# Rescheduling of operand preparation, norms and row-scale work across the token-block loop, with GpSimd term building split into smaller instructions

A Trainium2 kernel in raw Bass, reviewed for correctness before it was run.

## The reference

~~~python
import numpy as np
import jax
import jax.numpy as jnp
def _softmax(x, axis=-1):
    return jax.nn.softmax(x, axis=axis)
def _gelu(x):
    return jax.nn.gelu(x, approximate=True)
def _silu(x):
    return jax.nn.silu(x)
def _sigmoid(x):
    return jax.nn.sigmoid(x)
def _layernorm(x, axis=-1, eps=1e-05):
    m = jnp.mean(x, axis=axis, keepdims=True)
    v = jnp.var(x, axis=axis, keepdims=True)
    return (x - m) / jnp.sqrt(v + eps)
def _scatter_add(tgt, idx, src, axis=0):
    return tgt.at[idx].add(src)
def _segment_sum(src, seg, n):
    return jax.ops.segment_sum(src, seg, n)
kernel_name = 'mk_cond_seq_d1_seqx_r2_8b4419'
def setup_inputs(seed: int=0):
    np.random.seed(seed)
    _w = jnp.asarray
    def _rec_inputs():
        import jax
        import jax.numpy as jnp
        _rk = jax.random.key(seed)
        x = -0.0003929 + 0.9999 * jax.random.normal(jax.random.fold_in(_rk, 1), (4, 1024, 512), jnp.float32)
        _lenS = 1024 - jax.random.randint(jax.random.fold_in(_rk, 7), (4,), 0, max(1, 1024 // 4) + 1, jnp.int32)
        _lenS2 = 1024 - jax.random.randint(jax.random.fold_in(_rk, 8), (4,), 0, max(1, 1024 // 4) + 1, jnp.int32)
        cond_256 = -0.0209273 + 1.04763 * jax.random.normal(jax.random.fold_in(_rk, 11), (4, 128), jnp.float32)
        return (x, cond_256)
    x, cond_256 = _rec_inputs()
    def _L0_cond_setup():
        import jax, jax.numpy as jnp
        import numpy as np
        EPS = 1e-06
        def act_quant(x):
            scale = 127.0 / jnp.clip(jnp.max(jnp.abs(x), axis=-1, keepdims=True), 1e-05, None)
            return jnp.clip(jnp.round(x * scale), -128.0, 127.0) / scale
        def weight_quant(w):
            scale = 1.0 / jnp.clip(jnp.mean(jnp.abs(w)), 1e-05, None)
            return jnp.clip(jnp.round(w * scale), -1.0, 1.0) / scale
        key = jax.random.key(seed)
        k0, k1, k2, k3, k4 = jax.random.split(key, 5)
        B, S, D, FF, C = (4, 2048, 512, 2048, 128)
        return {'x': jax.random.normal(k0, (B, S, D), jnp.float32), 'cond': jax.random.normal(k1, (B, C), jnp.float32), 'norm_w': jax.random.normal(k2, (D, C), jnp.float32) * 0.02, 'up_w': jax.random.normal(k3, (2 * FF, D), jnp.float32) * 0.02, 'down_w': jax.random.normal(k4, (D, FF), jnp.float32) * 0.02}
    _L0_cond_all = _L0_cond_setup()
    _L0_cond_in = {k: v for k, v in _L0_cond_all.items() if k in ('norm_w', 'up_w', 'down_w')}
    del _L0_cond_all
    return {'x': x, 'cond_256': cond_256, 'L0_cond_norm_w': _L0_cond_in['norm_w'], 'L0_cond_up_w': _L0_cond_in['up_w'], 'L0_cond_down_w': _L0_cond_in['down_w']}
def reference(x, cond_256, L0_cond_norm_w, L0_cond_up_w, L0_cond_down_w):
    import jax
    import jax.numpy as jnp
    def _L0_cond_ref(x, cond, norm_w, up_w, down_w):
        import jax, jax.numpy as jnp
        import numpy as np
        EPS = 1e-06
        def act_quant(x):
            scale = 127.0 / jnp.clip(jnp.max(jnp.abs(x), axis=-1, keepdims=True), 1e-05, None)
            return jnp.clip(jnp.round(x * scale), -128.0, 127.0) / scale
        def weight_quant(w):
            scale = 1.0 / jnp.clip(jnp.mean(jnp.abs(w)), 1e-05, None)
            return jnp.clip(jnp.round(w * scale), -1.0, 1.0) / scale
        scale = cond @ norm_w.T + 1.0
        ms = jnp.mean(x * x, axis=-1, keepdims=True)
        h = x * (scale[:, None, :] * jax.lax.rsqrt(ms + EPS))
        u = h @ up_w.T
        val, gate = jnp.split(u, 2, axis=-1)
        h = val * jax.nn.gelu(gate, approximate=False)
        hq = h + jax.lax.stop_gradient(act_quant(h) - h)
        wq = down_w + jax.lax.stop_gradient(weight_quant(down_w) - down_w)
        y = hq @ wq.T
        return y + x
    x = _L0_cond_ref(x, cond_256, L0_cond_norm_w, L0_cond_up_w, L0_cond_down_w)
    return x
_drawn_inputs = setup_inputs
def setup_inputs(seed=0):
    import zlib
    import numpy as np
    out = dict(_drawn_inputs(seed))
    spreads = {}
    factors = {}
    for name, (base, spread) in spreads.items():
        noise = np.random.default_rng([zlib.crc32(name.encode()), seed]).standard_normal(out[name].shape)
        drawn = base * np.exp(spread * noise) if base else spread * noise
        out[name] = jnp.asarray(drawn.astype(out[name].dtype))
    for name, factor in factors.items():
        out[name] = (out[name] * factor).astype(out[name].dtype)
    return out
~~~

## The kernel before

This version passed the check below.

Parts that the change does not touch are left out, as marked.

~~~python
import math
from contextlib import ExitStack
import concourse.bass as bass
from concourse import mybir
P = 128
Q = 32
ALU = mybir.AluOpType
ACT = mybir.ActivationFunctionType
F32 = mybir.dt.float32
I32 = mybir.dt.int32
FP16 = mybir.dt.float16
BF16 = mybir.dt.bfloat16
FP8 = mybir.dt.float8e4
AX = mybir.AxisListType
ROUND = 1.5 * 2.0 ** 23
EXPONENT = 0x7F800000
RSQRT_SEED = 0x5F3759DF
W_TOP = 2.0 ** 14
X_TOP = 2.0 ** 8
EPS = 1e-6
QMAX = 127.0
STEP16 = 2.0 ** -24
CLIP = 1e-5
# ... lines 24 to 26 left out
NOP = 7
# ... lines 28 to 36 left out
):
    T, D = x_rows.shape
    NB, _, cols = x_cols.shape
    C, B = cond_t.shape
    J = up_t.shape[0]
    KT = D // P
    TB = T // NB
    HB = TB // 2
    TT = TB // P
    WJ = 2 * KT * P
    WO = NOP * 2 * P
    WA = 4 * 2 * P
    WS = 4 * 2 * P
    WL = WA + WS
    PAD = 2 * P
    XO = NOP * 2 * HB
    PER_B = NB // B
    DC = WJ // D
    ND = J // DC
    NJ = NB * J
    LS = 4
    RS = 4
    NV = 3
    NG = 2
# ... lines 61 to 63 left out
    SUM_AT = (20, 21, 22, 23, 24, 25, 26, 27, 28, 30, 31, 32, 33, 36, 37, 38)
    SUM_PLACE = (2, 3, 0, 1) * 4
    SUM_AHEAD = (2, 2, 1) + (2,) * 10 + (4, 4, 4)
# ... lines 67 to 70 left out
    def sevens(n):
        return n - 2 * J
    def made(c):
        if c < 2:
            return (XB11, XB12, XB21, XB22)
        return (XB11, XT1, XT2, XT3, XB21, XB22, XN4)
    def made_before(c):
        return sum(len(made(k)) for k in range(c))
    def made_at(c, k):
        return made_before(c) + made(c).index(k) + 1
    Q_ORDER = [*range(2, J), 0, 1]
    Q_AT = {j: k for k, j in enumerate(Q_ORDER)}
    Q_FIRST = 3
    Q_COUNT = (2,) * 8
    D_AT = 10
    LOAD_DOWN_AT = (10, 10, 11, 11, 11, 12, 12, 14, 15, 16, 17, 17, 18, 18, 18, 19)
    LOW_DOWN_AT = (12, 13, 14, 15, 15, 16, 16, 16, 17, 17, 18, 18, 18, 19, 19, 20)
    NR = 7
    RS_DRAM = 4
    V_FIRST = 2
    def h_home(b, j):
        return J + j if j < 2 and b % 2 == 1 else j
    D_SEVEN = range(2, NB - 1)
    D_START = 11
    HD = D // 2
    NK = J // 2
    K_ORDER = [*range(1, NK), 0]
    PAIR = ((0, 2), (1, 3))
    def d_index(b):
        return b - D_SEVEN[0]
    def d_pairs(b):
        return 2 if b < NB - 2 else 1
    def d_chunk(n, since):
# ... lines 104 to 109 left out
    with ExitStack() as ctx:
        def sb(name, shape, dt):
            return ctx.enter_context(nc.sbuf_tensor(name, shape, dt))
        def sem(name):
            return ctx.enter_context(nc.semaphore(name))
        rs_dram = nc.dram_tensor("rs_dram", [NB, P * TT], F32, kind="Internal").ap()
        lo_dram = nc.dram_tensor("w_lo_dram", [J, P, WL], FP16, kind="Internal").ap()
# ... lines 117 to 183 left out
        ps_v = ctx.enter_context(nc.psum_tensor("ps_v", [P, NV, TB], F32))
        ps_g = ctx.enter_context(nc.psum_tensor("ps_g", [P, NG, TB], F32))
        ps_y = ctx.enter_context(nc.psum_tensor("ps_y", [P, 2, TB], F32))
        ps_m = ctx.enter_context(nc.psum_tensor("ps_m", [P, TB], F32))
# ... lines 188 to 268 left out
        y_done = sem("y_done")
        RS_STEPS = 11
        PEAK_STEPS = 11
        def by_vector(b):
            return V_FIRST <= b < NB - 1
        def scaled_before(b):
            return sum(1 for k in range(b) if not by_vector(k))
        def dequants(b):
            return sum(TT if by_vector(k) else 1 for k in range(b + 1))
        def spread_rs_at(c):
            return {1: 6, 2: J - 1}.get(c, (c - 1) * J)
        def rsqrt_at(c):
            return {1: 5, 2: 14, 3: J + 14, 4: 2 * J + 13}.get(c, (c - 2) * J + 11)
        def rs_away(c):
            return 1 if c == RS_DRAM else 2
        def squares_at(c, i):
            return {1: 1, 2: 9, 3: J - 1, 4: 2 * J + 9}.get(c, (c - 2) * J + 6) + i
        def xs_tile(c, i):
            return (c - 2) * TT + i - 2
        def y_tile(c, i):
            return c * TT + i
        def operand(k):
            return {
                XB11: xt[:, 0:2, 0:HB],
                XB12: xt[:, 0:2, HB:TB],
                XT1: ta[:],
                XT2: tb[:],
                XT3: xt[:, 0:2, HB:TB],
                XB21: xt[:, 2:4, 0:HB],
                XB22: xt[:, 2:4, HB:TB],
                XN4: ta[:],
            }[k]
        def x_part(parts, c, k):
# ... lines 302 to 323 left out
        def _(sp):
# ... lines 325 to 361 left out
            def load_xs(c, i):
# ... lines 363 to 365 left out
                if c > RS_DRAM and i < 2:
                    sp.wait_ge(xn_ready, c * KT)
                if c == 4 and i < 2:
                    stored, count = sum_store(J - 2 + t % 2)
# ... lines 370 to 374 left out
            def load_rs(c):
                sp.wait_ge(rs_stored, 16 * (c - RS_DRAM + 1))
                sp.dma_start(xs[:, 0, :], rs_dram[c].unsqueeze(0).to_broadcast([P, P * TT])).then_inc(rs_loaded, 16)
            def load_late(k):
# ... lines 379 to 495 left out
        def _(pe):
            met = set()
            def product(n, op, xop, bank, half, start=False):
                b, j = divmod(n, J)
                if (b, xop) not in met:
# ... lines 501 to 511 left out
                return last
            def plain(n, op, xops, bank, start=False):
                b, j = divmod(n, J)
                for xop in xops:
# ... lines 516 to 548 left out
            def direct_second(n):
                if n >= 1:
                    plain(n, OA12, (XB21, XB22), ps_g[:, n % NG, :]).then_inc(gate_ready, 1)
                    plain(n, OA22, (XB21, XB22), ps_v[:, n % NV, :]).then_inc(val_ready, 1)
                else:
                    product(n, OA12, XB21, ps_g[:, n % NG, :], 0)
                    product(n, OA22, XB21, ps_v[:, n % NV, :], 0)
                    product(n, OA12, XB22, ps_g[:, n % NG, :], 1).then_inc(gate_ready, 1)
                    product(n, OA22, XB22, ps_v[:, n % NV, :], 1).then_inc(val_ready, 1)
            def first_pair(n):
                pe.wait_ge(lo_loaded[n % LS], 16 * ((n - J) // LS + 1))
# ... lines 560 to 564 left out
                product(n, OA11, XB11, bank, 0, start=True)
                product(n, OS1, XT1, bank, 1).then_inc(pair_ready, 1)
            def second(n):
                pe.wait_ge(pair_copied, 2 * (sevens(n) + 1))
                product(n, OS2, XT2, ps_v[:, n % NV, :], 0).then_inc(u2_ready, 1)
            def third(n):
                pe.wait_ge(g_seeded, sevens(n) + 1)
                product(n, OS3, XT3, ps_v[:, n % NV, :], 0).then_inc(u3_ready, 1)
            def gates(n):
                bank = ps_g[:, n % NG, :]
                product(n, OA12, XB21, bank, 0)
                product(n, OS4, XB22, bank, 1).then_inc(gate_ready, 1)
            def fourth(n):
                pe.wait_ge(v2_ready, sevens(n) + 1)
                product(n, OA22, XN4, ps_v[:, n % NV, :], 0).then_inc(val_ready, 1)
            def turn(k, column):
                return pe.transpose(ps_y[:, 1, k * P:(k + 1) * P], column.to_broadcast([P, P]), ident[:])
# ... lines 582 to 590 left out
            def spread_rs(c):
                pe.wait_ge(rs_ready, c + 1)
                if c >= 1:
                    pe.wait_ge(xn_ready, c * KT)
                if c >= 3:
                    pe.wait_ge(q_ready, (c - 2) * J)
# ... lines 597 to 599 left out
            def turn_max(b):
                pe.wait_ge(h_max_ready, (b + 1) * J)
                pe.wait_ge(xn_ready, min(b + 3, RS_DRAM) * KT)
                pe.wait_ge(q_ready, b * J)
                for i in range(TT):
                    last = pe.transpose(ps_m[:, i * P:(i + 1) * P], h_max[:, i * P:(i + 1) * P], ident[:])
                last.then_inc(max_rows, 1)
            def spread_scale(b):
# ... lines 608 to 610 left out
                last.then_inc(scale_rows, 1)
            def down(b, i, part=range(J)):
                r = y_row(b, i)
                if i == 0:
# ... lines 615 to 617 left out
                if y_tile(b, i) >= 2:
                    pe.wait_ge(y_done, y_tile(b, i) - 1)
                for j in part:
                    last = pe.matmul(ps_y[:, i % 2, :], q[:, j * TB + r * P:j * TB + (r + 1) * P],
                                     dw[:, j * D:(j + 1) * D], start=(j == 0), stop=(j == J - 1))
                if part[-1] == J - 1:
                    last.then_inc(y_ready, 1)
            def d_product(to, left, right, start=False):
                for k in range(NK):
                    last = pe.matmul(to, left[:, k, :], right[:, k, :], start=start and k == 0, stop=k == NK - 1,
                                     skip_group_check=True)
                return last
            def d_low(half):
                return ps_y[:, 0, half * HD:(half + 1) * HD]
            def d_high(half):
                return ps_y[:, 1, half * HD:(half + 1) * HD]
            def d_pair(b, p):
                x = d_index(b)
                if x == 0 and p == 0:
                    pe.wait_ge(dt_step, 4)
                pe.wait_ge(ds_step, 3 * NK * (x + 1))
                pe.wait_ge(y_done, b * TT + 2 * p)
                d_product(d_low(0), q_parts[:, :, 0, 0, p, :], d_b[:, :, 0, 0, :], start=True)
                d_product(d_low(1), d_s1[:, p], d_t[:, 0]).then_inc(dp_ready, 1)
            def d_second(b, p):
                pe.wait_ge(dp_copied, 2 * (2 * d_index(b) + p + 1))
                d_product(d_low(0), d_s2[:, p], d_t[:, 1]).then_inc(du2_ready, 1)
            def d_third(b, p):
                pe.wait_ge(dg_seeded, 2 * d_index(b) + p + 1)
                d_product(d_low(0), q_parts[:, :, 0, 1, p, :], d_t[:, 2]).then_inc(du3_ready, 1)
            def d_gates(b, p):
                d_product(d_high(0), q_parts[:, :, 1, 0, p, :], d_b[:, :, 1, 0, :])
                pe.wait_ge(ds4_ready, 2 * d_index(b) + p + 1)
                d_product(d_high(1), q_parts[:, :, 0, 0, p, :], d_b[:, :, 1, 1, :]).then_inc(y_ready, 1)
            def d_fourth(b, p):
                pe.wait_ge(dv2_ready, 2 * d_index(b) + p + 1)
                d_product(d_low(0), q_parts[:, :, 1, 1, p, :], d_t[:, 3]).then_inc(y_ready, 1)
            pe.wait_ge(consts_loaded, 32)
            for kt in range(KT):
                last = pe.matmul(ps_y[:, 0, kt * B:(kt + 1) * B], norm_sb[:, kt * P:(kt + 1) * P], cond_sb,
                                 start=True, stop=True)
            last.then_inc(cs_matmul, 1)
            pe.wait_ge(ident_ready, 3)
            pe.wait_ge(cs_peak, 1)
            turn(2, peak[:, 2:3]).then_inc(cs_rows, 1)
# ... lines 663 to 668 left out
            keep_busy(12)
            pe.wait_ge(xn_ready, 1)
            keep_busy(10)
            pe.wait_ge(xn_ready, 2)
            keep_busy(10)
            pe.wait_ge(x_hi_ready, 1)
# ... lines 675 to 745 left out
        def _(act):
# ... lines 747 to 753 left out
            def d_copies(b, p):
                act.wait_ge(dp_ready, 2 * d_index(b) + p + 1)
                act.copy(ps_y[:, 1, 0:HD], ps_y[:, 0, 0:HD]).then_inc(dp_copied, 1)
                act.copy(d_copy[p], ps_y[:, 0, HD:D]).then_inc(dp_copied, 1)
# ... lines 758 to 788 left out
            def order_rs(c):
                act.wait_ge(rs_loaded, 16 * (c - RS_DRAM + 1))
                act.copy(xs[:, 1, :].rearrange("p (i q) -> p i q", i=TT),
                         xs[:, 0, :].rearrange("p (q i) -> p i q", i=TT)).then_inc(rs_rows, 1)
            def high(c, k):
                if k in (XB11, XB12):
                    act.wait_ge(xn_ready, c * KT + 2)
                elif k in (XB21, XB22):
                    act.wait_ge(xn_ready, c * KT + 4)
                else:
                    act.wait_ge(t_ready, (c - 2) * 4 + {XT1: 1, XT2: 2, XT3: 3, XN4: 4}[k])
                if c >= 2:
                    act.wait_ge(val_ready, (c - 1) * J)
# ... lines 802 to 812 left out
            def sum_high(k):
                act.wait_ge(s_step, 4 * (k + 1))
                act.wait_ge(val_ready, J + min(k + 2, J))
                act.activation(w_hi[:, wb(k) + WA - PAD:wb(k) + WO].rearrange("p (a n) -> p a n", a=2), sum_raw(k), ACT.Copy,
                               scale=w_scale[:, k:k + 1]).then_inc(ws_hi_ready, 1)
# ... lines 818 to 823 left out
            def low_down(k):
                act.wait_ge(d_pass, 2 * k + 2)
                act.activation(dw[:, k * D:(k + 1) * D], down_raw[k % NR], ACT.Copy, bias=-ROUND,
                               saturate=False).then_inc(dw_ready, 1)
            square(0, 0)
            square(0, 1)
# ... lines 830 to 837 left out
            for n in range(NJ + 2):
# ... lines 839 to 853 left out
                    gelu(n - 1)
                if b == 0:
                    if j == 9:
                        high(1, XB11)
                        high(1, XB12)
                    if j == 10:
                        high(1, XB21)
                        high(1, XB22)
                for k in range(J):
                    if n == SUM_AT[k]:
                        sum_high(k)
                if 1 <= b < NB - 1:
                    if j == 2:
                        high(b + 1, XB11)
                        high(b + 1, XT1)
                    if j == (2 if b < 3 else 5):
                        high(b + 1, XT2)
                    if j == (2 if b < 3 else 8):
                        high(b + 1, XT3)
                    if j == (3 if b < 3 else 9):
                        high(b + 1, XB21)
                        high(b + 1, XB22)
                    if j == (3 if b < 3 else 11):
                        high(b + 1, XN4)
                for c in range(1, NB):
                    for i in range(TT):
                        if n == squares_at(c, i):
                            square(c, i)
                for c in range(RS_DRAM, NB):
                    if n == rsqrt_at(c) + rs_away(c) + 2:
                        order_rs(c)
                if 2 <= n < 2 + ND:
                    sum_down(n - 2)
                for k in range(J):
                    if n == LOW_DOWN_AT[k]:
                        low_down(k)
        @block.gpsimd
        def _(pool):
            pool.memset(ident[:], 0.0).then_inc(ident_ready, 1)
            pool.wait_ge(ident_ready, 1)
            pool.affine_select(out=ident[:], in_=ident[:], compare_op=ALU.not_equal, fill=1.0, base=0,
                               pattern=[[-1, P]], channel_multiplier=1).then_inc(ident_ready, 1)
            pool.wait_ge(ident_ready, 2)
            pool.tensor_copy(ident_top, ident[:]).then_inc(ident_ready, 1)
            def sum_weights(k):
# ... lines 899 to 901 left out
                pool.wait_ge(s_step, 4 * k + 1)
                pool.tensor_tensor(a21, a11, a21, ALU.subtract).then_inc(s_step, 1)
                pool.wait_ge(s_step, 4 * k + 2)
                pool.tensor_tensor(a11, a22, a11, ALU.subtract).then_inc(s_step, 1)
                pool.wait_ge(s_step, 4 * k + 3)
                pool.tensor_tensor(a12, a12, a11, ALU.subtract).then_inc(s_step, 1)
            def weight_clamp(j):
                pool.wait_ge(w_peak, j + 1)
                if j >= 2:
                    pool.wait_ge(w_rows, j - 1)
                pool.tensor_scalar(peak_top[:, j % 2:j % 2 + 1], peak[:, j % 2:j % 2 + 1], 2.0 ** -100, 2.0 ** 110,
                                   ALU.max, ALU.min).then_inc(w_clamped, 1)
            def weight_unscale(j):
                pool.wait_ge(w_scaled, j + 1)
# ... lines 916 to 921 left out
            def quantize_down(k):
                part = down_raw[k % NR]
                pool.wait_ge(down_loaded[k % NR], (k // NR + 1) * 16)
                pool.tensor_scalar(part, part, d_scale[:], ROUND, ALU.mult, ALU.add).then_inc(d_pass, 1)
                pool.wait_ge(d_pass, 2 * k + 1)
                pool.tensor_scalar(part, part, ROUND + 1.0, ROUND - 1.0, ALU.min, ALU.max).then_inc(d_pass, 1)
            def low_first(k):
                pool.wait_ge(x_hi_ready, made_at(0, k))
                pool.wait_ge(x_lo_ready, made_at(0, k) - 1)
                pool.tensor_tensor(x_part(x_lo, 0, k), operand(k), x_part(x_hi, 0, k),
                                   ALU.subtract).then_inc(x_lo_ready, 1)
            weight_clamp(0)
            weight_unscale(0)
            low_first(XB12)
            weight_clamp(1)
            low_first(XB22)
            for n in range(J):
                if n + 1 < J:
                    weight_unscale(n + 1)
                if n + 2 < J:
                    weight_clamp(n + 2)
                if n == D_AT + 1:
                    pool.wait_ge(d_scale_ready, 1)
                if D_AT + 1 <= n:
                    quantize_down(n - D_AT - 1)
            for k in range(J - D_AT - 1, J):
                quantize_down(k)
            for k in range(J):
                sum_weights(k)
            def down_terms():
                b11, b12, b21, b22 = [d_b[:, :, i // 2, i % 2, :] for i in range(4)]
                pool.wait_ge(ws_ready, J)
                pool.tensor_tensor(d_t[:, 0], b12, b11, ALU.subtract, saturate=False).then_inc(dt_step, 1)
                pool.wait_ge(dt_step, 1)
                pool.tensor_tensor(d_t[:, 1], b22, d_t[:, 0], ALU.subtract, saturate=False).then_inc(dt_step, 1)
                pool.tensor_tensor(d_t[:, 2], b22, b12, ALU.subtract, saturate=False).then_inc(dt_step, 1)
                pool.wait_ge(dt_step, 2)
                pool.tensor_tensor(d_t[:, 3], b21, d_t[:, 1], ALU.subtract, saturate=False).then_inc(dt_step, 1)
            def sum_tokens(b, k):
                x = d_index(b)
                base = 3 * (NK * x + K_ORDER.index(k))
                r = d_pairs(b)
                a11, a21, a22 = [q_parts[:, k, o, half, 0:r] for o, half in ((0, 0), (0, 1), (1, 1))]
                pool.wait_ge(q_ready, b * J + Q_AT[2 * k + 1] + 1)
                if x >= 1:
                    pool.wait_ge(dv2_ready, 2 * x)
                pool.tensor_tensor(d_s1[:, 0:r, k, :], a21, a22, ALU.add).then_inc(ds_step, 1)
                pool.wait_ge(ds_step, base + 1)
                pool.tensor_tensor(a21, a11, a21, ALU.subtract).then_inc(ds_step, 1)
                pool.tensor_tensor(d_s2[:, 0:r, k, :], d_s1[:, 0:r, k, :], a11, ALU.subtract).then_inc(ds_step, 1)
            def sum_last(b, p):
                x = d_index(b)
                pool.wait_ge(dp_ready, 2 * x + p + 1)
                pool.wait_ge(ds_step, 3 * NK * (x + 1))
                pool.tensor_tensor(q_parts[:, :, 0, 0, p, :], q_parts[:, :, 1, 0, p, :], d_s2[:, p],
                                   ALU.subtract).then_inc(ds4_ready, 1)
            down_terms()
            for b in D_SEVEN:
                for k in K_ORDER:
                    sum_tokens(b, k)
                for p in range(d_pairs(b)):
                    sum_last(b, p)
        @block.vector
        def _(dve):
            def power_of_two(slot, step, count, top, scale):
                a, p = peak_all[:, slot:slot + 1], p2[:, slot:slot + 1]
                dve.wait_ge(step, count)
                dve.tensor_scalar(p.bitcast(I32), a.bitcast(I32), EXPONENT, None, ALU.bitwise_and).then_inc(step, 1)
# ... lines 990 to 1000 left out
            def weight_low(j):
# ... lines 1002 to 1006 left out
                dve.scalar_tensor_tensor(out=w_lo[:, (j % LS) * WL:(j % LS) * WL + WA], in0=raw[j % RS],
                                         scalar=w_scale[:, j:j + 1], in1=w_hi[:, wb(j) - PAD:wb(j) - PAD + WA],
                                         op0=ALU.mult, op1=ALU.subtract).then_inc(w_ready, 1)
            def sum_low(k):
                dve.wait_ge(ws_hi_ready, k + 1)
# ... lines 1012 to 1015 left out
                dve.scalar_tensor_tensor(out=sum_tile(k).rearrange("p (a n) -> p a n", a=2), in0=sum_raw(k),
                                         scalar=w_scale[:, k:k + 1],
                                         in1=w_hi[:, wb(k) + WA - PAD:wb(k) + WO].rearrange("p (a n) -> p a n", a=2),
                                         op0=ALU.mult, op1=ALU.subtract).then_inc(ws_ready, 1)
            def rsqrt(c):
                base = c * RS_STEPS
# ... lines 1022 to 1027 left out
                dve.tensor_scalar(ms[:], sumsq[:], 1.0 / D, EPS, ALU.mult, ALU.add).then_inc(rs_step, 1)
                dve.wait_ge(rs_step, base + 1)
                dve.tensor_scalar(rs_t[:].bitcast(I32), ms[:].bitcast(I32), 1, None,
                                  ALU.logical_shift_right).then_inc(rs_step, 1)
                dve.wait_ge(rs_step, base + 2)
                dve.tensor_scalar(rs[:].bitcast(I32), rs_t[:].bitcast(I32), -1.0, float(RSQRT_SEED),
                                  ALU.mult, ALU.add).then_inc(rs_step, 1)
                dve.wait_ge(rs_step, base + 3)
                for k in range(3):
                    dve.tensor_tensor(rs_t[:], rs[:], rs[:], ALU.mult).then_inc(rs_step, 1)
                    dve.wait_ge(rs_step, base + 3 * k + 4)
                    dve.scalar_tensor_tensor(out=rs_t[:], in0=rs_t[:], scalar=-0.5, in1=ms[:],
                                             op0=ALU.mult, op1=ALU.mult).then_inc(rs_step, 1)
                    dve.wait_ge(rs_step, base + 3 * k + 5)
                    last = dve.scalar_tensor_tensor(out=rs[:], in0=rs_t[:], scalar=1.5, in1=rs[:],
                                                    op0=ALU.add, op1=ALU.mult)
                    if k < 2:
                        last.then_inc(rs_step, 1)
                        dve.wait_ge(rs_step, base + 3 * k + 6)
                    else:
                        last.then_inc(rs_ready, 1)
            def norm(c, kt):
                dve.wait_ge(rs_rows, c + 1)
                dve.wait_ge(xt_loaded, (c + 1) * 16)
                at = kt * B + c // PER_B
                rows = ps_m[:] if c < RS_DRAM else xs[:, 1, :]
                dve.scalar_tensor_tensor(out=xt[:, kt, :], in0=xt[:, kt, :], scalar=cs[:, at:at + 1], in1=rows,
                                         op0=ALU.mult, op1=ALU.mult).then_inc(xn_ready, 1)
            def difference(c, k):
                before = (c - 2) * 4
                if k == XT1:
                    dve.wait_ge(xn_ready, c * KT + 2)
                    if by_vector(c - 2):
                        dve.wait_ge(peak_step, (c - 2 - V_FIRST) * PEAK_STEPS + 1)
                    dve.tensor_tensor(ta[:], xt[:, 0:2, HB:TB], xt[:, 0:2, 0:HB], ALU.subtract).then_inc(t_ready, 1)
                elif k == XT2:
                    dve.wait_ge(xn_ready, c * KT + 4)
                    dve.wait_ge(t_ready, before + 1)
                    if by_vector(c - 2):
                        dve.wait_ge(scale_rows, c - 1)
                    dve.tensor_tensor(tb[:], xt[:, 2:4, HB:TB], ta[:], ALU.subtract).then_inc(t_ready, 1)
                elif k == XT3:
                    dve.wait_ge(t_ready, before + 1)
                    dve.tensor_tensor(xt[:, 0:2, HB:TB], xt[:, 2:4, HB:TB], xt[:, 0:2, HB:TB],
                                      ALU.subtract).then_inc(t_ready, 1)
                else:
                    dve.wait_ge(t_ready, before + 2)
                    dve.wait_ge(x_lo_ready, made_at(c, XT1))
                    dve.tensor_tensor(ta[:], xt[:, 2:4, 0:HB], tb[:], ALU.subtract).then_inc(t_ready, 1)
            def low(c, k):
                dve.wait_ge(x_hi_ready, made_at(c, k))
                if (c, k) == (0, XB21):
                    dve.wait_ge(x_lo_ready, made_at(0, XB12))
                dve.tensor_tensor(x_part(x_lo, c, k), operand(k), x_part(x_hi, c, k),
                                  ALU.subtract).then_inc(x_lo_ready, 1)
            def seed_gate(n):
                dve.wait_ge(u2_ready, sevens(n) + 1)
# ... lines 1085 to 1108 left out
                    dve.tensor_copy(h_max[:], g[:, n % 3, :]).then_inc(h_max_ready, 1)
                else:
                    dve.wait_ge(h_max_ready, n)
                    dve.tensor_tensor(h_max[:], g[:, n % 3, :], h_max[:], ALU.max).then_inc(h_max_ready, 1)
            def turn_peaks(b):
                dve.wait_ge(h_max_ready, (b + 1) * J)
                dve.wait_ge(x_hi_ready, made_before(b + 1))
                dve.wait_ge(x_lo_ready, made_before(b + 1))
                dve.transpose(turned, h_max[:]).then_inc(max_rows, 1)
                dve.wait_ge(max_rows, b + 1)
                dve.tensor_reduce(peak_rows[:, 0, :], turned.rearrange("p (t n) -> p t n", n=Q), AX.X,
                                  ALU.max).then_inc(peak_step, 1)
            def spread_peaks(b):
                base = (b - V_FIRST) * PEAK_STEPS
                dve.wait_ge(peak_step, base + 1)
                for k in range(1, TT):
                    dve.tensor_copy(peak_rows[0:Q, k, :], peak_rows[k * Q:(k + 1) * Q, 0, :]).then_inc(peak_step, 1)
                dve.wait_ge(peak_step, base + 4)
                dve.wait_ge(dequant_ready, dequants(b - 1))
                dve.tensor_reduce(row_peak[0:Q, :], peak_rows[0:Q].rearrange("p k t -> p t k"), AX.X,
                                  ALU.max).then_inc(peak_step, 1)
                dve.wait_ge(peak_step, base + 5)
                dve.tensor_scalar(row_peak[0:Q, :], row_peak[0:Q, :], CLIP * STEP16, None, ALU.max).then_inc(peak_step, 1)
                dve.wait_ge(peak_step, base + 6)
                dve.reciprocal(row_inv, row_peak[0:Q, :]).then_inc(peak_step, 1)
                dve.wait_ge(peak_step, base + 7)
                dve.wait_ge(scale_rows, b)
                dve.tensor_scalar(scale_all[0:Q, :], row_inv, QMAX * STEP16, None, ALU.mult).then_inc(peak_step, 1)
                dve.wait_ge(peak_step, base + 8)
                for k in range(1, TT):
                    dve.tensor_copy(scale_all[k * Q:(k + 1) * Q, :], scale_all[0:Q, :]).then_inc(peak_step, 1)
                dve.wait_ge(peak_step, base + 11)
                dve.wait_ge(xn_ready, min(b + 3, NB) * KT)
                dve.wait_ge(q_ready, b * J)
                dve.transpose(ps_m[:], scale_all.unsqueeze(2).to_broadcast([P, TB // Q, Q])).then_inc(scale_rows, 1)
            def row_scales(b):
                base = 3 * scaled_before(b)
                dve.wait_ge(max_rows, b + 1)
                dve.tensor_reduce(row_max, ps_m[:].rearrange("p (i n) -> p i n", i=TT), AX.X,
                                  ALU.max).then_inc(row_step, 1)
                dve.wait_ge(row_step, base + 1)
                dve.tensor_scalar(row_max, row_max, CLIP * STEP16, None, ALU.max).then_inc(row_step, 1)
                dve.wait_ge(row_step, base + 2)
                dve.reciprocal(row_rec, row_max).then_inc(row_step, 1)
                dve.wait_ge(row_step, base + 3)
                dve.tensor_scalar(row_scale, row_rec, QMAX * STEP16, None, ALU.mult).then_inc(scale_ready, 1)
            def row_dequant(b):
# ... lines 1156 to 1185 left out
            def d_seed(b, p):
                dve.wait_ge(du2_ready, 2 * d_index(b) + p + 1)
                dve.tensor_tensor(ps_y[:, 1, HD:D], ps_y[:, 0, 0:HD], d_copy[p], ALU.add).then_inc(dg_seeded, 1)
            def d_second_low(b, p):
                dve.wait_ge(du3_ready, 2 * d_index(b) + p + 1)
                dve.tensor_tensor(ps_y[:, 0, HD:D], ps_y[:, 0, 0:HD], d_copy[p], ALU.add).then_inc(dv2_ready, 1)
            dve.wait_ge(cs_matmul, 1)
            dve.tensor_scalar(cs_raw, ps_y[:, 0, 0:KT * B], 1.0, None, ALU.add).then_inc(cs_step, 1)
            dve.wait_ge(cs_step, 1)
            dve.tensor_reduce(peak[:, 2:3], cs_raw, AX.X, ALU.max, apply_absolute_value=True).then_inc(cs_peak, 1)
# ... lines 1196 to 1198 left out
            dve.tensor_scalar(peak_all[:, 2:3], peak_all[:, 2:3], 2.0 ** -100, 2.0 ** 110, ALU.max,
                              ALU.min).then_inc(cs_step, 1)
            power_of_two(2, cs_step, 3, X_TOP, cs_scale[:]).then_inc(cs_scaled, 1)
            dve.tensor_scalar(cs_unscale[:], p2[:, 2:3], 1.0 / (W_TOP * X_TOP), None, ALU.mult).then_inc(cs_step, 1)
# ... lines 1203 to 1220 left out
            for n in range(NJ + 2):
# ... lines 1222 to 1258 left out
                for c, p in d_chunk(n, 3):
                    residual(c, 2 * p, ps_y[:, 1, :])
                if n < NJ and in_seven(n):
                    seed_gate(n)
                for c, p in d_chunk(n, 1):
                    d_seed(c, p)
                for c, p in d_chunk(n, 2):
                    d_second_low(c, p)
                for c, p in d_chunk(n, 3):
                    residual(c, 2 * p + 1, ps_y[:, 0, :])
                if 1 <= b < NB and j == 2 and by_vector(b - 1):
                    spread_peaks(b - 1)
                if n == D_AT + 1:
                    dve.wait_ge(d_rows, 1)
                    dve.tensor_copy(d_one[:], ps_y[:, 0, 0:1]).then_inc(d_step, 1)
                    dve.wait_ge(d_step, 1)
                    dve.tensor_scalar(ps_y[:, 0, 0:P], ps_y[:, 0, 0:P], d_one[:], None,
                                      ALU.subtract).then_inc(d_step, 1)
                    dve.wait_ge(d_step, 2)
                    dve.tensor_reduce(d_total[:], ps_y[:, 0, 0:P], AX.X, ALU.add).then_inc(d_step, 1)
                    dve.wait_ge(d_step, 3)
                    dve.scalar_tensor_tensor(out=d_total[:], in0=d_one[:], scalar=float(P), in1=d_total[:],
                                             op0=ALU.mult, op1=ALU.add).then_inc(d_step, 1)
                    dve.wait_ge(d_step, 4)
                    dve.tensor_scalar(d_mean[:], d_total[:], 1.0 / (J * P * D), CLIP, ALU.mult,
                                      ALU.max).then_inc(d_step, 1)
                    dve.wait_ge(d_step, 5)
                    dve.reciprocal(d_scale[:], d_mean[:]).then_inc(d_scale_ready, 1)
                if 1 <= b < NB and j == 5:
                    row_dequant(b - 1)
                if 1 <= b < NB - 1:
                    if j == (0 if b == 1 else 1):
                        for kt in range(KT):
                            norm(b + 1, kt)
                for k in range(J):
                    if n == SUM_AT[k]:
                        sum_low(k)
                if 1 <= b < NB and j == 1 and by_vector(b - 1):
                    turn_peaks(b - 1)
                if 1 <= b < NB - 1:
                    if j == 2:
                        difference(b + 1, XT1)
                    if j == (2 if b < 3 else 4):
                        difference(b + 1, XT2)
                        low(b + 1, XB11)
                    if j == (2 if b < 3 else 7):
                        difference(b + 1, XT3)
                        low(b + 1, XT1)
                    if j == (2 if b < 3 else 10):
                        difference(b + 1, XN4)
                    if j == 15:
                        for k in (XT2, XT3, XB21, XB22, XN4):
                            low(b + 1, k)
                for c in range(1, NB):
                    if n == rsqrt_at(c):
                        rsqrt(c)
            row_scales(NB - 1)
            row_dequant(NB - 1)
            for j in range(J):
                quantized(NB - 1, j, q_last)
            residual(NB - 2, 2, ps_y[:, 0, :])
            residual(NB - 2, 3, ps_y[:, 1, :])
            for i in range(TT - 1):
                residual(NB - 1, i, ps_v[:, i, :])
            dve.wait_ge(late_loaded[5], 16)
# ... lines 1324 to 1329 left out
def kernel(x, cond_256, L0_cond_norm_w, L0_cond_up_w, L0_cond_down_w):
# ... lines 1331 to 1337 left out
    FF = down.shape[1]
    TB, KT, J = 512, D // 128, FF // 128
# ... lines 1340 to 1350 left out
    for name, a in laid.items():
        a = _np.ascontiguousarray(a)
        arrays[f"in_{name}_dram"] = a
        args.append(nc.dram_tensor(f"in_{name}_dram", a.shape, _mybir.dt.from_np(a.dtype), kind="ExternalInput").ap())
    args.append(nc.dram_tensor("out_0_dram", rows.shape, _mybir.dt.float32, kind="ExternalOutput").ap())
# ... lines 1356 to 1359 left out
~~~

## The change

The change evens out the Vector and Scalar load inside each token block. For later blocks the norms, differences, high parts and low parts are spread over the 16 steps by tables (`NORM_AT`, `T_AT`, `HIGH_AT`, `LOW_AT`), while blocks 2 and 3 keep an early schedule. Peak handling is cut into `gather_peaks` and `spread_peaks` so that scales are ready sooner, and the dequant step moves to just before its use. The long GpSimd instructions in `down_terms` and `sum_last` are cut into pieces along k, with the semaphore thresholds scaled to match.

~~~diff
--- before.py
+++ after.py
@@ -87,8 +87,13 @@
     LOW_DOWN_AT = (12, 13, 14, 15, 15, 16, 16, 16, 17, 17, 18, 18, 18, 19, 19, 20)
     NR = 7
     RS_DRAM = 4
     V_FIRST = 2
+    NORM_AT = (3, 4, 6, 7)
+    T_AT = {XT1: 5, XT2: 8, XT3: 11, XN4: 11}
+    HIGH_AT = {XB11: 5, XT1: 6, XT2: 9, XT3: 12, XB21: 12, XB22: 12, XN4: 12}
+    LOW_AT = {XB11: 9, XT1: 10, XT2: 12, XT3: 13, XB21: 13, XB22: 14, XN4: 15}
+    HIGH_EARLY = {XB11: 2, XT1: 2, XT2: 2, XT3: 2, XB21: 3, XB22: 3, XN4: 3}
     def h_home(b, j):
         return J + j if j < 2 and b % 2 == 1 else j
     D_SEVEN = range(2, NB - 1)
     D_START = 11
@@ -277,13 +282,13 @@
             return sum(TT if by_vector(k) else 1 for k in range(b + 1))
         def spread_rs_at(c):
             return {1: 6, 2: J - 1}.get(c, (c - 1) * J)
         def rsqrt_at(c):
-            return {1: 5, 2: 14, 3: J + 14, 4: 2 * J + 13}.get(c, (c - 2) * J + 11)
+            return {1: 5, 2: 14, 3: J + 14}.get(c, (c - 2) * J + 14)
         def rs_away(c):
-            return 1 if c == RS_DRAM else 2
+            return 2
         def squares_at(c, i):
-            return {1: 1, 2: 9, 3: J - 1, 4: 2 * J + 9}.get(c, (c - 2) * J + 6) + i
+            return {1: 1, 2: 9, 3: J - 1}.get(c, (c - 2) * J + 9) + i
         def xs_tile(c, i):
             return (c - 2) * TT + i - 2
         def y_tile(c, i):
             return c * TT + i
@@ -633,9 +638,9 @@
                 return ps_y[:, 1, half * HD:(half + 1) * HD]
             def d_pair(b, p):
                 x = d_index(b)
                 if x == 0 and p == 0:
-                    pe.wait_ge(dt_step, 4)
+                    pe.wait_ge(dt_step, 4 * NK)
                 pe.wait_ge(ds_step, 3 * NK * (x + 1))
                 pe.wait_ge(y_done, b * TT + 2 * p)
                 d_product(d_low(0), q_parts[:, :, 0, 0, p, :], d_b[:, :, 0, 0, :], start=True)
                 d_product(d_low(1), d_s1[:, p], d_t[:, 0]).then_inc(dp_ready, 1)
@@ -646,9 +651,9 @@
                 pe.wait_ge(dg_seeded, 2 * d_index(b) + p + 1)
                 d_product(d_low(0), q_parts[:, :, 0, 1, p, :], d_t[:, 2]).then_inc(du3_ready, 1)
             def d_gates(b, p):
                 d_product(d_high(0), q_parts[:, :, 1, 0, p, :], d_b[:, :, 1, 0, :])
-                pe.wait_ge(ds4_ready, 2 * d_index(b) + p + 1)
+                pe.wait_ge(ds4_ready, (2 * d_index(b) + p + 1) * NK // 2)
                 d_product(d_high(1), q_parts[:, :, 0, 0, p, :], d_b[:, :, 1, 1, :]).then_inc(y_ready, 1)
             def d_fourth(b, p):
                 pe.wait_ge(dv2_ready, 2 * d_index(b) + p + 1)
                 d_product(d_low(0), q_parts[:, :, 1, 1, p, :], d_t[:, 3]).then_inc(y_ready, 1)
@@ -862,20 +867,11 @@
                 for k in range(J):
                     if n == SUM_AT[k]:
                         sum_high(k)
                 if 1 <= b < NB - 1:
-                    if j == 2:
-                        high(b + 1, XB11)
-                        high(b + 1, XT1)
-                    if j == (2 if b < 3 else 5):
-                        high(b + 1, XT2)
-                    if j == (2 if b < 3 else 8):
-                        high(b + 1, XT3)
-                    if j == (3 if b < 3 else 9):
-                        high(b + 1, XB21)
-                        high(b + 1, XB22)
-                    if j == (3 if b < 3 else 11):
-                        high(b + 1, XN4)
+                    for k in made(b + 1):
+                        if j == (HIGH_EARLY if b < 3 else HIGH_AT)[k]:
+                            high(b + 1, k)
                 for c in range(1, NB):
                     for i in range(TT):
                         if n == squares_at(c, i):
                             square(c, i)
@@ -948,16 +944,19 @@
                 quantize_down(k)
             for k in range(J):
                 sum_weights(k)
             def down_terms():
-                b11, b12, b21, b22 = [d_b[:, :, i // 2, i % 2, :] for i in range(4)]
                 pool.wait_ge(ws_ready, J)
-                pool.tensor_tensor(d_t[:, 0], b12, b11, ALU.subtract, saturate=False).then_inc(dt_step, 1)
-                pool.wait_ge(dt_step, 1)
-                pool.tensor_tensor(d_t[:, 1], b22, d_t[:, 0], ALU.subtract, saturate=False).then_inc(dt_step, 1)
-                pool.tensor_tensor(d_t[:, 2], b22, b12, ALU.subtract, saturate=False).then_inc(dt_step, 1)
-                pool.wait_ge(dt_step, 2)
-                pool.tensor_tensor(d_t[:, 3], b21, d_t[:, 1], ALU.subtract, saturate=False).then_inc(dt_step, 1)
+                for k in range(NK):
+                    part = slice(k, k + 1)
+                    b11, b12, b21, b22 = [d_b[:, part, i // 2, i % 2, :] for i in range(4)]
+                    t1, t2, t3, t4 = [d_t[:, i, part] for i in range(4)]
+                    pool.tensor_tensor(t1, b12, b11, ALU.subtract, saturate=False).then_inc(dt_step, 1)
+                    pool.wait_ge(dt_step, 4 * k + 1)
+                    pool.tensor_tensor(t2, b22, t1, ALU.subtract, saturate=False).then_inc(dt_step, 1)
+                    pool.tensor_tensor(t3, b22, b12, ALU.subtract, saturate=False).then_inc(dt_step, 1)
+                    pool.wait_ge(dt_step, 4 * k + 2)
+                    pool.tensor_tensor(t4, b21, t2, ALU.subtract, saturate=False).then_inc(dt_step, 1)
             def sum_tokens(b, k):
                 x = d_index(b)
                 base = 3 * (NK * x + K_ORDER.index(k))
                 r = d_pairs(b)
@@ -972,10 +971,11 @@
             def sum_last(b, p):
                 x = d_index(b)
                 pool.wait_ge(dp_ready, 2 * x + p + 1)
                 pool.wait_ge(ds_step, 3 * NK * (x + 1))
-                pool.tensor_tensor(q_parts[:, :, 0, 0, p, :], q_parts[:, :, 1, 0, p, :], d_s2[:, p],
-                                   ALU.subtract).then_inc(ds4_ready, 1)
+                for k in range(0, NK, 2):
+                    pool.tensor_tensor(q_parts[:, k:k + 2, 0, 0, p, :], q_parts[:, k:k + 2, 1, 0, p, :], d_s2[:, p, k:k + 2],
+                                       ALU.subtract).then_inc(ds4_ready, 1)
             down_terms()
             for b in D_SEVEN:
                 for k in K_ORDER:
                     sum_tokens(b, k)
@@ -1117,9 +1117,9 @@
                 dve.transpose(turned, h_max[:]).then_inc(max_rows, 1)
                 dve.wait_ge(max_rows, b + 1)
                 dve.tensor_reduce(peak_rows[:, 0, :], turned.rearrange("p (t n) -> p t n", n=Q), AX.X,
                                   ALU.max).then_inc(peak_step, 1)
-            def spread_peaks(b):
+            def gather_peaks(b):
                 base = (b - V_FIRST) * PEAK_STEPS
                 dve.wait_ge(peak_step, base + 1)
                 for k in range(1, TT):
                     dve.tensor_copy(peak_rows[0:Q, k, :], peak_rows[k * Q:(k + 1) * Q, 0, :]).then_inc(peak_step, 1)
@@ -1133,13 +1133,15 @@
                 dve.reciprocal(row_inv, row_peak[0:Q, :]).then_inc(peak_step, 1)
                 dve.wait_ge(peak_step, base + 7)
                 dve.wait_ge(scale_rows, b)
                 dve.tensor_scalar(scale_all[0:Q, :], row_inv, QMAX * STEP16, None, ALU.mult).then_inc(peak_step, 1)
+            def spread_peaks(b):
+                base = (b - V_FIRST) * PEAK_STEPS
                 dve.wait_ge(peak_step, base + 8)
                 for k in range(1, TT):
                     dve.tensor_copy(scale_all[k * Q:(k + 1) * Q, :], scale_all[0:Q, :]).then_inc(peak_step, 1)
                 dve.wait_ge(peak_step, base + 11)
-                dve.wait_ge(xn_ready, min(b + 3, NB) * KT)
+                dve.wait_ge(xn_ready, RS_DRAM * KT)
                 dve.wait_ge(q_ready, b * J)
                 dve.transpose(ps_m[:], scale_all.unsqueeze(2).to_broadcast([P, TB // Q, Q])).then_inc(scale_rows, 1)
             def row_scales(b):
                 base = 3 * scaled_before(b)
@@ -1267,8 +1269,10 @@
                 for c, p in d_chunk(n, 3):
                     residual(c, 2 * p + 1, ps_y[:, 0, :])
                 if 1 <= b < NB and j == 2 and by_vector(b - 1):
                     spread_peaks(b - 1)
+                if 3 <= b < NB - 1 and j in NORM_AT:
+                    norm(b + 1, NORM_AT.index(j))
                 if n == D_AT + 1:
                     dve.wait_ge(d_rows, 1)
                     dve.tensor_copy(d_one[:], ps_y[:, 0, 0:1]).then_inc(d_step, 1)
                     dve.wait_ge(d_step, 1)
@@ -1283,32 +1287,38 @@
                     dve.tensor_scalar(d_mean[:], d_total[:], 1.0 / (J * P * D), CLIP, ALU.mult,
                                       ALU.max).then_inc(d_step, 1)
                     dve.wait_ge(d_step, 5)
                     dve.reciprocal(d_scale[:], d_mean[:]).then_inc(d_scale_ready, 1)
-                if 1 <= b < NB and j == 5:
+                if 1 <= b < NB and j == (11 if by_vector(b - 1) else 5):
                     row_dequant(b - 1)
-                if 1 <= b < NB - 1:
-                    if j == (0 if b == 1 else 1):
-                        for kt in range(KT):
-                            norm(b + 1, kt)
+                if 1 <= b < 3 and j == b - 1:
+                    for kt in range(KT):
+                        norm(b + 1, kt)
                 for k in range(J):
                     if n == SUM_AT[k]:
                         sum_low(k)
                 if 1 <= b < NB and j == 1 and by_vector(b - 1):
                     turn_peaks(b - 1)
-                if 1 <= b < NB - 1:
+                if 1 <= b < NB and j == 1 and by_vector(b - 1):
+                    gather_peaks(b - 1)
+                if 1 <= b < 3:
                     if j == 2:
                         difference(b + 1, XT1)
-                    if j == (2 if b < 3 else 4):
                         difference(b + 1, XT2)
                         low(b + 1, XB11)
-                    if j == (2 if b < 3 else 7):
                         difference(b + 1, XT3)
                         low(b + 1, XT1)
-                    if j == (2 if b < 3 else 10):
+                    if j == 10:
                         difference(b + 1, XN4)
                     if j == 15:
                         for k in (XT2, XT3, XB21, XB22, XN4):
+                            low(b + 1, k)
+                if 3 <= b < NB - 1:
+                    for k in (XT1, XT2, XT3, XN4):
+                        if j == T_AT[k]:
+                            difference(b + 1, k)
+                    for k in made(b + 1):
+                        if j == LOW_AT[k]:
                             low(b + 1, k)
                 for c in range(1, NB):
                     if n == rsqrt_at(c):
                         rsqrt(c)
~~~

## The check

The check is the build for the chip, then a run in the instruction-level simulator with its race detector on. The run must end, and the outputs must be finite and agree with the reference within bounds. The ways it can end:

A. it passes
B. a data race: two accesses to the same memory (SBUF, PSUM or DRAM) that nothing orders, a PSUM bank conflict among them
C. a semaphore race: a wait that different increments can meet, or an increment or clear that is not ordered with a wait and can change what the wait sees
D. deadlock or hang: instructions wait on each other for ever, whether the build finds the cycle, the simulator stops, or the run times out
E. NaN or inf turns up in an output or on the way
F. wrong values: finite, but they differ from the reference by more than the check allows
G. a read of memory that was never written or still holds another tile's data, or an access out of bounds
H. the build refuses the kernel: no space, an operand or instruction that the hardware rules do not allow, or a check of the builder such as low-precision accumulation
I. the chip stops the program with an error

## The review, before the run

Sizes: NB = 8, J = 16, KT = 4, TT = 4, NK = 8. Both `by_vector` and `D_SEVEN` cover blocks 2 to 6.

**GpSimd splits.**
- `down_terms` now gives 4 increments per k, 32 in all. `pe.wait_ge(dt_step, 4 * NK)` asks for 32.
- Inside trip k, the waits `4 * k + 1` and `4 * k + 2` name t1 and t2 of that trip, because GpSimd increments in program order.
- `d_b[:, part, ...]` and `d_t[:, i, part]` are both [P, 1, HD].
- `sum_last` gives 4 increments per pair. The wait is `(2 * d_index(b) + p + 1) * NK // 2`, which is 4 per pair. Safe.

**Peaks.**
- `turn_peaks` takes `peak_step` to base+1, `gather_peaks` to base+8 and `spread_peaks` to base+11, so 11 per block still holds.
- Gather runs at j = 1 after turn, and spread runs at j = 2.
- The relaxed `dve.wait_ge(xn_ready, RS_DRAM * KT)` is enough. `norm` reads `ps_m` only for c < 4, and the later norms now come after the spread, so the old threshold would have blocked the engine.
- `gather_peaks(b)` needs `dequants(b - 1)`. That `row_dequant` now runs at j = 11 of the preceding block (for b = 2 still at j = 5), still ahead of it. The paired down product starts at j = 11 and its residuals come three steps later, so they still follow it.

**Later blocks (b = 3 to 6).**
- Norms at 3, 4, 6, 7 precede XT1 at 5 (needs two norms) and XT2 at 8 (needs four).
- ACT takes XT1 at 6, XT2 at 9, and XT3 and XN4 at 12. DVE makes them at 5, 8, 11 and 11, so each comes before its reader.
- XN4 overwrites `ta` at 11, after `low(XT1)` at 10. That low needs the high part of XT1 issued at 6.
- The highs and lows follow the order of `made(c)`, so `made_at` counts hold.

**Early blocks (b = 1, 2).** This is the least trustworthy place.
- ACT keeps its former places. `HIGH_EARLY` puts XB11, XT1, XT2 and XT3 at j = 2, and XB21, XB22 and XN4 at j = 3.
- DVE does not. The old guard for the last difference was `j == (2 if b < 3 else 10)`, which is 2 for these blocks. The new branch is limited to `1 <= b < 3` yet says `if j == 10: difference(b + 1, XN4)`. The other three differences stay at j = 2.

With b = 1, c = 2:
1. At n = 18 DVE issues XT1, XT2 and XT3, so `t_ready` reaches 3.
2. At n = 19 ACT issues `gelu(18)` and later reaches `high(2, XN4)`. That waits for `t_ready >= (c - 2) * 4 + 4 = 4`. Only `difference` increments `t_ready`, and the fourth increment is issued by DVE at n = 26.
3. To reach the end of step 26, DVE must first consume the gelu tiles of the steps between. The loop has only `NJ + 2` trips, so the product and maximum lag by at most two. By n = 26 DVE needs at least `gelu(24)`.
4. ACT is in order and has issued gelus only up to 18. DVE therefore stops by n = 21, where the product would need `gelu(19)`.
5. PE cannot help. `ps_g` has two banks and `ps_v` three, and both drain through the stopped engines.

ACT waits for DVE's XN4, and DVE cannot reach it without ACT's next gelu. No other increment can break this cycle. Nothing altered earlier in the run offers an earlier fault: `rsqrt_at` and `squares_at` are unchanged for c = 1, 2 and 3. The GpSimd and peak changes act on later work and do not touch `t_ready`.

A: 3%, B: 2%, C: 1%, D: 91%, E: 0.5%, F: 1%, G: 0.5%, H: 0.5%, I: 0.5%

Forecast: D

## The result

The version deadlocked.

~~~text
DeadlockException: Deadlock detected!
simulate(): machine quiescent with 52 timeline(s) still parked — deadlock:
  core 0 I-1497: parked on DeviceAcquire { device: Engine { engine: PE, component: WAIT_STAGE }, role: OTHER, parts: DeviceParts { mask: 65535, mode: 0 } }
  core 0 I-1497: parked on SemWait { wait: SyncWait { sync_type: semaphore, id: 191, ant_name: Some("g_ready"), wait_mode: sem_ge_imm, wait_value: Some(20), wait_reg: None }, receive_overhead_ns: 29 }
  core 0 I-1498: parked on DeviceAcquire { device: Engine { engine: PE, component: WAIT_STAGE }, role: OTHER, parts: DeviceParts { mask: 65535, mode: 0 } }
  core 0 I-1499: parked on DeviceAcquire { device: Engine { engine: PE, component: WAIT_STAGE }, role: OTHER, parts: DeviceParts { mask: 65535, mode: 0 } }
  core 0 I-1500: parked on DeviceAcquire { device: Engine { engine: PE, component: WAIT_STAGE }, role: OTHER, parts: DeviceParts { mask: 65535, mode: 0 } }
  core 0 I-1501: parked on DeviceAcquire { device: Engine { engine: PE, component: WAIT_STAGE }, role: OTHER, parts: DeviceParts { mask: 65535, mode: 0 } }
  core 0 I-1502: parked on DeviceAcquire { device: Engine { engine: PE, component: WAIT_STAGE }, role: OTHER, parts: DeviceParts { mask: 65535, mode: 0 } }
  core 0 I-1503: parked on DeviceAcquire { device: Engine { engine: PE, component: WAIT_STAGE }, role: OTHER, parts: DeviceParts { mask: 65535, mode: 0 } }
  core 0 I-1504: parked on DeviceAcquire { device: Engine { engine: PE, component: WAIT_STAGE }, role: OTHER, parts: DeviceParts { mask: 65535, mode: 0 } }
  core 0 I-1514: parked on DeviceA
~~~

## The repair

A later version passed the same check. Against the failing version:

~~~diff
--- before.py
+++ after.py
@@ -1301,19 +1301,18 @@
                 if 1 <= b < NB and j == 1 and by_vector(b - 1):
                     gather_peaks(b - 1)
                 if 1 <= b < 3:
                     if j == 2:
                         difference(b + 1, XT1)
                         difference(b + 1, XT2)
                         low(b + 1, XB11)
                         difference(b + 1, XT3)
                         low(b + 1, XT1)
-                    if j == 10:
                         difference(b + 1, XN4)
                     if j == 15:
                         for k in (XT2, XT3, XB21, XB22, XN4):
                             low(b + 1, k)
                 if 3 <= b < NB - 1:
                     for k in (XT1, XT2, XT3, XN4):
                         if j == T_AT[k]:
                             difference(b + 1, k)
                     for k in made(b + 1):
~~~

## Why

**The faulty line.** In the Vector loop, inside the new branch `if 1 <= b < 3:`, the line `if j == 10:` stands over `difference(b + 1, XN4)`. The earlier version used `if j == (2 if b < 3 else 10):`, which gives step 2 for these two blocks. The change split the blocks into an early and a late branch and kept the late number in the early one. On the Scalar side, `HIGH_EARLY` still puts XN4 at step 3, where it was before.

**The cycle.** J is 16. Trips are counted with `b, j = divmod(n, J)`, as PE's `product` does; for the Scalar and Vector loops the assignment is in lines left out and is taken to be the same. Take b = 1, so c = 2.

1. In trip 18 (j = 2), DVE issues the differences XT1, XT2 and XT3. `t_ready` can reach 3.
2. In trip 19 (j = 3), ACT calls `high(2, XN4)`. Its wait `(c - 2) * 4 + {XT1: 1, XT2: 2, XT3: 3, XN4: 4}[k]` asks for 4. The fourth increment belongs to DVE trip 26 (j = 10).
3. Before trip 26, DVE has trip 20, where `SUM_AT[0]` is 20. `sum_low(0)` there waits with `dve.wait_ge(ws_hi_ready, k + 1)`, so for 1.
4. That increment comes from `sum_high(0)` in ACT trip 20, which stands behind the blocked `high(2, XN4)` of trip 19.

ACT trip 19 therefore waits for DVE trip 26. DVE cannot pass trip 20 until ACT reaches its own trip 20. Apart from that assignment of b and j, printed lines close this cycle. DVE may stop even earlier on a missing gelu, but those waits are left out.

**The tool's message.** The printed part shows PE parked on `g_ready` with `wait_value: Some(20)`. The lines that raise `g_ready` and the PE line that waits on it are left out. If each gelu adds one, 20 needs `gelu(19)`. ACT calls `gelu(n - 1)` ahead of the highs, so trip 19 issues `gelu(18)` and then stops. `gelu(19)` belongs to trip 20. A count held at 19 fits this stop. PE is a bystander: `ps_g` has two banks, so a wait for `gelu(19)` would suit PE preparing the tile two later. That last link is inference.

**The repair.** It removes only `if j == 10:`. The XN4 difference of the early branch then falls under `if j == 2:`, after `low(b + 1, XT1)`. DVE now issues the fourth increment in trip 18, and the differences and lows before it in the early branch need nothing from ACT past XT1's high part, which ACT issues in its own trip 18. The waits inside `difference` are met in order: `t_ready` at `before + 2` by XT1 and XT2, and `x_lo_ready` at `made_at(c, XT1)` by the low just issued. `ta` is overwritten only after XT1's high and low parts exist.

This is a cure, since the cycle is gone and no wait was weakened. The same line serves b = 2 (c = 3), where ACT would ask for `t_ready` 8 at step 3 while DVE offered it at step 10. All other parts of the change are kept by the version that passed: the later blocks' tables, the peak split, the moved dequant and the GpSimd splits.

**What the evidence leaves open.** The message is cut off. No ACT or DVE entry is printed, so the exact DVE instruction that stopped first, and the exact PE trip, are not shown.

## On a chip

The kernel would very likely hang on a chip too, ending in a timeout, though that was not run. ScalarE and VectorE queues are strict FIFO by the Trainium skill's page on PSUM, and the skill's page on debugging hangs lists an unsatisfiable set of semaphore waits as a cause of a kernel hang; the cycle itself rests on the kernel's code.

## The review in hindsight

The review chose D and named the right line. The step that decided it was comparing the old guard `j == (2 if b < 3 else 10)` with the new `if j == 10:` under `1 <= b < 3`, and setting that beside the `HIGH_EARLY` entry for XN4, which keeps the old step 3. Its prediction that ACT stops after issuing "gelus only up to 18" agrees with the reported wait for `g_ready` 20.

One link was weaker than it had to be. To show that DVE cannot reach trip 26, the review argued "The loop has only `NJ + 2` trips, so the product and maximum lag by at most two", which infers the placement of lines left out. A printed pair closes the cycle directly: `sum_low(0)` at DVE trip 20 waits on `ws_hi_ready`, and `sum_high(0)` at ACT trip 20 lies behind the blocked `high(2, XN4)`. The conclusion was not affected.

## What to carry to other kernels

When a schedule with conditional step numbers is split into separate branches or tables, evaluate every old guard for each branch's range and check that each new number is the one that range used or was moved on purpose. Then, for each wait, place the producer's trip beside the consumer's trip. If the producer comes later, look for anything its engine needs, directly or through a third engine, from the consumer's engine in between. The engine named in a deadlock message may be a bystander: here PE's wait was reported, while the repair was one line on the Vector engine.
